# A change to a kernel

A Trainium2 kernel in raw Bass. Each change is traced through the code before it is run; then its result is given, and at the end why.

## The inputs

From the reference program:

~~~python
kernel_name = 'mk_recurrent_d1_jaxref_r8_d03f1b'
_drawn_inputs = setup_inputs
def setup_inputs(seed: int=0):
    np.random.seed(seed)
    _w = jnp.asarray
    def _L0_attn_setup():
        import jax, jax.numpy as jnp
        import numpy as np
        B, SQ, H = (2, 256, 256)
        NH = 16
        HN = H // NH
        key = jax.random.key(seed)
        ks = jax.random.split(key, 6)
        query = jax.random.normal(ks[0], (B, SQ, H), dtype=jnp.float32)
        k_in = jax.random.normal(ks[1], (B, SQ, H), dtype=jnp.float32)
        v_in = jax.random.normal(ks[2], (B, SQ, H), dtype=jnp.float32)
        Wqkv = jax.random.normal(ks[3], (3 * H, H), dtype=jnp.float32) * (1.0 / np.sqrt(H))
        Wproj = jax.random.normal(ks[4], (H, H), dtype=jnp.float32) * (1.0 / np.sqrt(H))
        bproj = jnp.zeros((H,), dtype=jnp.float32)
        return {'query': query, 'key': k_in, 'value': v_in, 'Wqkv': Wqkv, 'Wproj': Wproj, 'bproj': bproj}
    _L0_attn_in = _L0_attn_setup()
    def _L0_ffn_setup():
        import jax, jax.numpy as jnp
        import numpy as np
        L, N, E, H, K = (256, 8, 256, 1024, 8)
        key = jax.random.key(seed)
        ks = jax.random.split(key, 6)
        return {'x': jax.random.normal(ks[0], (L, N, E), dtype=jnp.float32), 'proj1': jax.random.normal(ks[1], (H, E), dtype=jnp.float32) * 0.02, 'proj1_bias': jax.random.normal(ks[2], (H,), dtype=jnp.float32) * 0.02, 'proj2': jax.random.normal(ks[3], (E, H), dtype=jnp.float32) * 0.02, 'proj2_bias': jax.random.normal(ks[4], (E,), dtype=jnp.float32) * 0.02, 'gate_w': jax.random.normal(ks[5], (E, K), dtype=jnp.float32)}
    _L0_ffn_in = _L0_ffn_setup()
    _d = {'L0_attn_query': _L0_attn_in['query'], 'L0_attn_key': _L0_attn_in['key'], 'L0_attn_value': _L0_attn_in['value'], 'L0_attn_Wqkv': _L0_attn_in['Wqkv'], 'L0_attn_Wproj': _L0_attn_in['Wproj'], 'L0_attn_bproj': _L0_attn_in['bproj'], 'L0_ffn_proj1': _L0_ffn_in['proj1'], 'L0_ffn_proj1_bias': _L0_ffn_in['proj1_bias'], 'L0_ffn_proj2': _L0_ffn_in['proj2'], 'L0_ffn_proj2_bias': _L0_ffn_in['proj2_bias'], 'L0_ffn_gate_w': _L0_ffn_in['gate_w']}
    _x0 = _d['L0_attn_query']
    _d['L0_attn_query'] = jax.random.normal(jax.random.fold_in(jax.random.key(seed), 1), (4, 256, 256), dtype=_x0.dtype)
    del _x0
    return _d
def setup_inputs(seed=0):
    import zlib
    import numpy as np
    out = dict(_drawn_inputs(seed))
    spreads = {'L0_attn_bproj': (0.0, 2.0)}
    factors = {'L0_attn_Wqkv': 6.253,
     'L0_attn_Wproj': 6.218,
     'L0_ffn_proj1': 5.661,
     'L0_ffn_proj1_bias': 8.0,
     'L0_ffn_proj2': 4.859,
     'L0_ffn_proj2_bias': 8.0}
    for name, (base, spread) in spreads.items():
        noise = np.random.default_rng([zlib.crc32(name.encode()), seed]).standard_normal(out[name].shape)
        drawn = base * np.exp(spread * noise) if base else spread * noise
        out[name] = jnp.asarray(drawn.astype(out[name].dtype))
    for name, factor in factors.items():
        out[name] = (out[name] * factor).astype(out[name].dtype)
    return out
~~~

## The kernel

This version passes the check below.

~~~python
import concourse.bass as bass
from concourse import mybir
from contextlib import ExitStack
B, SQ, E = 4, 256, 256
NH, HN = 16, 16
F = 1024
P = 128
TOK = B * SQ
TT = TOK // P
HALF = TOK // 2
KC = E // P
FC = F // P
EPS = 1e-5
SCALE = HN ** -0.5
HP = NH // 2
GROUPS = B * 4
STK = 48
STM = STK + 2
WARM = 5
AHEAD = 6
BURST = 3
VW = HN + 1
PAIRS = [(j, b) for half in range(2) for j in range(HP // 2) for b in (2 * half, 2 * half + 1)]
def build_order():
    order = [("XT", 0), ("XT", 1)] + [("QK", 0, i) for i in range(4)]
    order += [("XT", 2), ("XT", 3)] + [("QK", 1, i) for i in range(4)]
    order += [("V", 0, p) for p in range(2)]
    order += [("F1", n) for n in range(FC)]
    order += [("V", 1, p) for p in range(2)]
    ffn = [("F2", u, part) for u in range(TT) for part in range(4)]
    filler = [(s, 1) for s in ffn[:4 * TT // 2]] + [(("F1", n), 1.9) for n in range(FC, 2 * FC)]
    filler += [(s, 1) for s in ffn[4 * TT // 2:4 * TT // 2 + AHEAD]]
    ffn = ffn[4 * TT // 2 + AHEAD:]
    bursts = [range(n, min(n + BURST, 2 * len(PAIRS))) for n in range(0, 2 * len(PAIRS), BURST)]
    share = sum(w for _, w in filler) / len(bursts)
    at, turn = 0, [[], []]
    for n, burst in enumerate(bursts):
        while filler and at < (n + 1) * share - 0.5:
            step, w = filler.pop(0)
            order.append(step)
            at += w
        order += [("MT", j) for j in turn.pop(0) if j < 2] + [("S", u) for u in burst]
        turn.append([PAIRS[u // 2][0] for u in burst if u % 2 and PAIRS[u // 2][1] == B - 1])
    assert not filler
    order.append(ffn.pop(0))
    for g in range(GROUPS):
        j, b = divmod(g, B)
        order += [("ST", 2 * g), ("ST", 2 * g + 1)]
        if g >= 1:
            order.append(("PV", g - 1))
        if g <= 1:
            order += [("GATE", 2 * g), ("GATE", 2 * g + 1)]
        if g >= 1 and (j == 0 or b <= 1):
            order.append(ffn.pop(0))
        if g in (1, 2):
            order.append(("MT", g + 1))
        if g == GROUPS - 2:
            order.append(("GATE", TT - 1))
        if b == 3:
            order.append(("TURN", 0, j))
        if b == 1 and j >= 1:
            order.append(("TURN", 1, j - 1))
        if b >= 2 and j >= 1:
            u = 2 * (j - 1) + b - 2
            if g < GROUPS - 1:
                order += [("PJ", u, 0), ("PJ", u, 1), ("FIN", u)]
            else:
                order += [("PJ", u, 0), ("PV", g), ("PJ", u, 1)]
    assert not ffn
    return order + [("PJ", 6, 0), ("PJ", 7, 0), ("TURN", 1, 3), ("FIN", 5), ("PJ", 6, 1), ("FIN", 6),
                    ("PJ", 7, 1), ("FIN", 7)]
def layer_kernel(nc, x, wqkv, w1, b1, w2, b2, wp, bp, out):
    f32, f32r = mybir.dt.float32, mybir.dt.float32r
    ALU, ACT, AX = mybir.AluOpType, mybir.ActivationFunctionType, mybir.AxisListType
    order = build_order()
    def steps(*kinds):
        return [s for s in order if s[0] in kinds]
    ctx = ExitStack()
    with ctx:
        def sem(name):
            return ctx.enter_context(nc.semaphore(name))
        slab = 53184
        arena = ctx.enter_context(nc.sbuf_tensor("arena", [P, slab], f32))
        base = nc.sbuf_base - slab * 4
        used = [0]
        def at(name, shape, dtype, where=None):
            size = 4
            for n in shape[1:]:
                size *= n
            if where is None:
                where = used[0]
                used[0] += (size + 31) // 32 * 32
                assert used[0] <= slab * 4, (name, used[0])
            return nc.alloc_sbuf_tensor_at(name, shape, dtype, offset=base + where)
        KB = 1024
        hT_at = used[0]
        hTh = at("hTh", [P, FC, HALF], f32r)
        hTl_at = used[0]
        hTl = at("hTl", [P, FC, HALF], f32r)
        hG = at("hG", [P, FC, HALF], f32, hTl_at)
        xs = at("xs", [P, TT, E], f32, hT_at)
        stage_at = used[0]
        stage = at("stage", [P, 2, 4, 2, HALF], f32r)
        PT = at("PT", [P, 4, 2, 2, SQ], f32, stage_at)
        ctxn = at("ctxn", [P, KC, SQ], f32, stage_at + 16 * KB)
        ctxT = at("ctxT", [P, KC, SQ], f32, stage_at + 18 * KB)
        wph = at("wph", [P, KC, E], f32r, stage_at + 20 * KB)
        wpl = at("wpl", [P, KC, E], f32r, stage_at + 22 * KB)
        cTh = at("cTh", [P, 2, KC, SQ], f32r, stage_at + 24 * KB)
        cTl = at("cTl", [P, 2, KC, SQ], f32r, stage_at + 28 * KB)
        qs = at("qs", [P, HP, TOK], f32r)
        ks = at("ks", [P, HP, TOK], f32r)
        xTh_at = used[0]
        xTh = at("xTh", [P, KC, TOK], f32r)
        xTl_at = used[0]
        xTl = at("xTl", [P, KC, TOK], f32r)
        xb = at("xb", [P, TT, E], f32, xTh_at)
        fin = at("fin", [P, 4, E], f32, xTl_at)
        bg = at("bg", [P, 2, E], f32, xTl_at + 4 * KB)
        w1h = at("w1h", [P, KC, F], f32r)
        w1l_at = used[0]
        w1l = at("w1l", [P, KC, F], f32r)
        w1_raw = at("w1_raw", [P, KC, F], f32, w1l_at)
        w2h = at("w2h", [P, FC, E], f32r)
        w2l_at = used[0]
        w2l = at("w2l", [P, FC, E], f32r)
        w2_raw = at("w2_raw", [P, FC, E], f32, w2l_at)
        wps = at("wps", [P, KC, E], f32)
        wq_at = used[0]
        wqh = at("wqh", [P, 3, KC, E], f32r)
        wql_at = used[0]
        wql = at("wql", [P, 3, KC, E], f32r)
        wqkv_raw = at("wqkv_raw", [P, 3, KC, E], f32, wql_at)
        gate = at("gate", [P, TT, E], f32, wq_at)
        th = at("th", [P, 4, E], f32, wq_at + 8 * KB)
        VA = at("VA", [P, TT, NH, VW], f32)
        ident = at("ident", [P, P], f32)
        th_more = at("th_more", [P, E], f32)
        warm = at("warm", [P, HALF // 2], f32, stage_at)
        cd_at = used[0]
        cd = at("cd", [P, 2, SQ], f32)
        ones = at("ones", [2, SQ], f32, cd_at)
        b1s = at("b1s", [P, FC], f32)
        b2s = at("b2s", [P, E], f32)
        bps = at("bps", [P, E], f32)
        stats = at("stats", [P, TT, 6], f32)
        mv = at("mv", [P, TT, 2], f32)
        veps = at("veps", [P, TT], f32)
        mhalf = at("mhalf", [P, TT], f32)
        rstd = at("rstd", [P, TT], f32)
        negm = at("negm", [P, HP // 2, 2, 2, 2, B], f32)
        mm = at("mm", [2 * HP * 2, 2, 2, P], f32r)
        rc = at("rc", [P, 2, SQ // 32], f32)
        bank = ctx.enter_context(nc.psum_tensor("bank", [P, 8, HALF], f32))
        x_in = [sem(f"x_in{b}") for b in range(B)]
        wqkv_in = [sem(f"wqkv_in{c}") for c in range(3)]
        w1_in, w2_in, wp_in, bias_in = (sem(n) for n in ("w1_in", "w2_in", "wp_in", "bias_in"))
        x_again = sem("x_again")
        stored = [sem(f"stored{u}") for u in range(TT)]
        ident_set, ident_ready, ones_ready, va_ones, mhalf_set = (
            sem(n) for n in ("ident_set", "ident_ready", "ones_ready", "va_ones", "mhalf_set"))
        wqkv_hi, wqkv_lo, w1_hi, w1_lo, w2_hi, w2_lo = (
            sem(n) for n in ("wqkv_hi", "wqkv_lo", "w1_hi", "w1_lo", "w2_hi", "w2_lo"))
        stats_done, mv_done, veps_done, rstd_done, xn_done = (
            sem(n) for n in ("stats_done", "mv_done", "veps_done", "rstd_done", "xn_done"))
        xt_made, xt_hi, xt_lo = sem("xt_made"), sem("xt_hi"), sem("xt_lo")
        qk_made, qk_hi, qk_lo = sem("qk_made"), sem("qk_hi"), sem("qk_lo")
        v_made, v_out, f1_made, gelu_done = sem("v_made"), sem("v_out"), sem("f1_made"), sem("gelu_done")
        h_hi, h_lo, warm_set = sem("h_hi"), sem("h_lo"), sem("warm_set")
        stacked = [sem(f"stacked{h}") for h in range(2)]
        ones_rows = sem("ones_rows")
        s_made, max_done, st_made, exp_done = sem("s_made"), sem("max_done"), sem("st_made"), sem("exp_done")
        mt_made, m_hi, m_lo = sem("mt_made"), sem("m_hi"), sem("m_lo")
        m_rows = [sem(f"m_rows{j}") for j in range(HP // 2)]
        pv_made, cd_out, rc_done, norm_done = (sem(n) for n in ("pv_made", "cd_out", "rc_done", "norm_done"))
        turned, ct_hi, ct_lo, wp_hi, wp_lo = (sem(n) for n in ("turned", "ct_hi", "ct_lo", "wp_hi", "wp_lo"))
        f2_made, b2_half, yh_done, th_done, gate_done, bg_done, xb_done = (
            sem(n) for n in ("f2_made", "b2_half", "yh_done", "th_done", "gate_done", "bg_done", "xb_done"))
        pj_made, gated, fin_done = sem("pj_made"), sem("gated"), sem("fin_done")
        first_s = order.index(("S", 0))
        ring = ("QK", "V", "F1", "MT")
        def banks():
            home, free, taken, turn, count = {}, {}, {}, 0, {}
            for n, s in enumerate(order):
                kind = s[0]
                if kind in ("GATE", "TURN", "FIN") or (kind == "F2" and s[2] > 0) or (kind == "PJ" and s[2] > 0):
                    continue
                count[kind] = count.get(kind, 0) + 1
                if kind == "XT":
                    home[s] = (2 * (s[1] % 2), 2 * (s[1] % 2) + 1)
                elif kind == "S":
                    home[s] = (2 * (s[1] % 3), 2 * (s[1] % 3) + 1)
                elif kind == "ST":
                    home[s] = (4, 5) if s[1] % 2 == 0 else (0, 1)
                elif kind == "PV":
                    home[s] = (2 + s[1] % 2,)
                elif s[:2] == ("PJ", TT - 2):
                    home[s] = (4,)
                elif kind == "F2" and s[1] >= TT // 2:
                    home[s] = (7 - s[1] % 2,)
                elif s == ("MT", 0) or (kind in ring and kind != "MT") or kind == "F2":
                    home[s] = (5 + turn % 3,) if n < first_s and kind != "F2" else (6 + turn % 2,)
                    turn += 1
                elif kind == "MT" or s[:2] == ("PJ", TT - 1):
                    home[s] = (6,)
                else:
                    home[s] = (7,)
                free[s] = list(dict.fromkeys(taken[k] for k in home[s] if k in taken))
                done = {"XT": xt_lo, "QK": qk_lo, "V": v_out, "F1": gelu_done, "F2": yh_done, "MT": m_lo, "S": max_done,
                        "ST": exp_done, "PV": cd_out, "PJ": gated}[kind]
                for k in home[s]:
                    taken[k] = (done, count[kind] * (KC if kind == "XT" else 1))
            return home, free
        home, free = banks()
        def bank_of(*s):
            return bank[:, home[s][0], :]
        def th_of(u):
            return th[:, u % 5, :] if u % 5 < 4 else th_more[:]
        def scores_of(*s):
            return bank[:, home[s][0]:home[s][0] + 2, :].rearrange("p a (q c) -> p a q c", q=2)
        block = ctx.enter_context(nc.Block())
        @block.sync
        def _(sp):
            x_t = x.rearrange("(b p t) e -> p b (t e)", p=P, t=2)
            out_t = out.rearrange("(b p t) e -> p b t e", p=P, t=2)
            for b in range(2):
                sp.dma_start(xs[:, 2 * b:2 * b + 2, :], x_t[:, b, :]).then_inc(x_in[b], 16)
            for c in range(3):
                sp.dma_start(wqkv_raw[:, c], wqkv[c]).then_inc(wqkv_in[c], 16)
            for b in range(2, B):
                sp.dma_start(xs[:, 2 * b:2 * b + 2, :], x_t[:, b, :]).then_inc(x_in[b], 16)
            sp.dma_start(w1_raw[:], w1).then_inc(w1_in, 16)
            sp.dma_start(w2_raw[:], w2).then_inc(w2_in, 16)
            for m in range(4):
                for odd in range(2):
                    row, src = 32 * m + HN * odd, 4 * HN * odd + HN * m
                    sp.dma_start(wps[row:row + HN], wp[src:src + HN]).then_inc(wp_in, 16)
            sp.wait_ge(ones_ready, 1)
            for par in range(2):
                sp.dma_start(ks[64 * par + STK:64 * par + STM, :, :].bitcast(f32)
                             .rearrange("p h (b t) -> p (h b) t", t=SQ),
                             ones[0:2, None, :].to_broadcast([2, HP * B, SQ])).then_inc(ones_rows, 16)
            for h in range(2):
                cols = slice(h * HALF, (h + 1) * HALF)
                for i in range(4):
                    stack, parts = (qs, (0, 0, 1)) if i < 2 else (ks, (0, 1, 0))
                    sp.wait_ge(qk_hi, 4 * h + i + 1)
                    sp.wait_ge(qk_lo, 4 * h + i + 1)
                    for n, part in enumerate(parts):
                        row = 64 * (i % 2) + n
                        sp.dma_start(stack[row:row + STK:3, :, cols].bitcast(f32),
                                     stage[:, h, i, part, :].bitcast(f32)).then_inc(stacked[h], 16)
            for j in range(HP // 2):
                if j == 2:
                    sp.wait_ge(f1_made, 2 * FC)
                    sp.dma_start(xb[:].rearrange("p (b t) e -> p b (t e)", t=2), x_t).then_inc(x_again, 16)
                sp.wait_ge(m_hi, j + 1)
                sp.wait_ge(m_lo, j + 1)
                for qt in range(2):
                    for part in range(2):
                        rows = qs[STK + part:P:64, 2 * j:2 * j + 2, :].rearrange("a h (b q t) -> a (h b) q t", q=2, t=P)
                        sp.dma_start(rows[:, :, qt, :].bitcast(f32),
                                     mm[qt * NH:(qt + 1) * NH, j % 2, part, :].bitcast(f32)).then_inc(m_rows[j], 16)
            for u in range(TT):
                sp.wait_ge(fin_done, u + 1)
                sp.dma_start(out_t[:, u // 2, u % 2, :],
                             fin[:, u % 4, :]).then_inc(stored[u], 16)
            for u in range(TT):
                sp.wait_ge(stored[u], 16)
        @block.gpsimd
        def _(pool):
            nc.gpsimd.memset(mhalf[:], -0.5).then_inc(mhalf_set, 1)
            nc.gpsimd.memset(ident[:], 0.0).then_inc(ident_set, 1)
            pool.wait_ge(ident_set, 1)
            nc.gpsimd.affine_select(out=ident[:], in_=ident[:], compare_op=ALU.not_equal, fill=1.0, base=0,
                                    pattern=[[-1, P]], channel_multiplier=1).then_inc(ident_ready, 1)
            nc.gpsimd.memset(ones[:], 1.0).then_inc(ones_ready, 1)
            nc.gpsimd.memset(VA[:, :, :, HN:VW], 1.0).then_inc(va_ones, 1)
            def rsqrt(b):
                pool.wait_ge(veps_done, b + 1)
                nc.gpsimd.tensor_tensor(rstd[:, 2 * b:2 * b + 2], veps[:, 2 * b:2 * b + 2],
                                        mhalf[:, 2 * b:2 * b + 2], ALU.pow).then_inc(rstd_done, 1)
            pool.wait_ge(mhalf_set, 1)
            rsqrt(0)
            rsqrt(1)
            for c in range(3):
                pool.wait_ge(wqkv_hi, c + 1)
                nc.gpsimd.tensor_tensor(wql[:, c], wqkv_raw[:, c], wqh[:, c].bitcast(f32),
                                        ALU.subtract).then_inc(wqkv_lo, 1)
            rsqrt(2)
            rsqrt(3)
            for kc in range(KC):
                pool.wait_ge(w1_hi, kc + 1)
                nc.gpsimd.tensor_tensor(w1l[:, kc, :], w1_raw[:, kc, :], w1h[:, kc, :].bitcast(f32),
                                        ALU.subtract).then_inc(w1_lo, 1)
            for q in range(2):
                pool.wait_ge(w2_hi, q + 1)
                fs = slice(4 * q, 4 * q + 4)
                nc.gpsimd.tensor_tensor(w2l[:, fs, :], w2_raw[:, fs, :], w2h[:, fs, :].bitcast(f32),
                                        ALU.subtract).then_inc(w2_lo, 1)
            for n in range(2 * FC):
                pool.wait_ge(h_hi, n + 1)
                nc.gpsimd.tensor_tensor(hTl[:, n % FC, :], hG[:, n % FC, :], hTh[:, n % FC, :].bitcast(f32),
                                        ALU.subtract).then_inc(h_lo, 1)
            pool.wait_ge(wp_hi, 1)
            nc.gpsimd.tensor_tensor(wpl[:], wps[:], wph[:].bitcast(f32), ALU.subtract).then_inc(wp_lo, 1)
            pool.wait_ge(x_again, 16)
            pool.wait_ge(bias_in, 48)
            for u in range(TT):
                pool.wait_ge(gate_done, u + 1)
                if u >= 2:
                    pool.wait_ge(xb_done, u - 1)
                nc.gpsimd.tensor_tensor(bg[:, u % 2, :], gate[:, u, :], bps[:], ALU.mult).then_inc(bg_done, 1)
                pool.wait_ge(bg_done, u + 1)
                nc.gpsimd.tensor_tensor(xb[:, u, :], xb[:, u, :], bg[:, u % 2, :], ALU.add).then_inc(xb_done, 1)
        @block.scalar
        def _(act):
            act.dma_start(b1s[:], b1).then_inc(bias_in, 16)
            act.dma_start(b2s[:], b2.to_broadcast([P, E])).then_inc(bias_in, 16)
            act.dma_start(bps[:], bp.to_broadcast([P, E])).then_inc(bias_in, 16)
            act.wait_ge(warm_set, 1)
            nc.scalar.activation(rc[0:1, 0, 0:1], warm[0:1, 0:1], ACT.Gelu)
            def split_wqkv(c):
                act.wait_ge(wqkv_in[c], 16)
                nc.scalar.activation(wqh[:, c], wqkv_raw[:, c], ACT.Copy).then_inc(wqkv_hi, 1)
            split_wqkv(0)
            split_wqkv(1)
            n_qk = n_v = n_f1 = n_mt = 0
            for s in order:
                if s[0] == "XT":
                    b = s[1]
                    act.wait_ge(xt_made, b + 1)
                    for kc in range(KC):
                        nc.scalar.activation(xTh[:, kc, b * SQ:(b + 1) * SQ], bank[:, home[("XT", b)][kc], 0:SQ],
                                             ACT.Copy).then_inc(xt_hi, 1)
                    if b == 0:
                        split_wqkv(2)
                elif s[0] == "QK":
                    h, i = s[1:]
                    act.wait_ge(qk_made, n_qk + 1)
                    nc.scalar.activation(stage[:, h, i, 0, :], bank_of(*s), ACT.Copy,
                                         scale=SCALE if i < 2 else 1.0).then_inc(qk_hi, 1)
                    n_qk += 1
                    if n_qk in (5, 6):
                        act.wait_ge(w1_in, 16)
                        kc = n_qk - 5
                        nc.scalar.activation(w1h[:, kc, :], w1_raw[:, kc, :], ACT.Copy).then_inc(w1_hi, 1)
                    if n_qk == 8:
                        act.wait_ge(w2_in, 16)
                        for q in range(2):
                            fs = slice(4 * q, 4 * q + 4)
                            nc.scalar.activation(w2h[:, fs, :], w2_raw[:, fs, :], ACT.Copy).then_inc(w2_hi, 1)
                elif s[0] == "V":
                    h, p = s[1:]
                    act.wait_ge(v_made, n_v + 1)
                    tt = 4 * h + 2 * p
                    nc.scalar.activation(VA[:, tt:tt + 2, :, 0:HN],
                                         bank_of(*s).rearrange("p (t n d) -> p t n d", t=2, d=HN),
                                         ACT.Copy).then_inc(v_out, 1)
                    n_v += 1
                elif s[0] == "F1":
                    f = s[1] % FC
                    if n_f1 == 0:
                        act.wait_ge(bias_in, 48)
                        act.wait_ge(xt_made, B)
                    if n_f1 == FC:
                        act.wait_ge(wp_in, 128)
                        act.wait_ge(stacked[1], 192)
                        nc.scalar.activation(wph[:], wps[:], ACT.Copy).then_inc(wp_hi, 1)
                        act.wait_ge(f2_made, TT // 2)
                    act.wait_ge(f1_made, n_f1 + 1)
                    nc.scalar.activation(hG[:, f, :], bank_of(*s), ACT.Gelu,
                                         bias=b1s[:, f:f + 1]).then_inc(gelu_done, 1)
                    n_f1 += 1
                    act.wait_ge(gelu_done, n_f1)
                    nc.scalar.activation(hTh[:, f, :], hG[:, f, :], ACT.Copy).then_inc(h_hi, 1)
                elif s[0] == "MT":
                    if s[1] >= 2:
                        act.wait_ge(m_rows[s[1] - 2], 64)
                    act.wait_ge(mt_made, n_mt + 1)
                    nc.scalar.activation(mm[:, s[1] % 2, 0, :], bank_of(*s)[0:2 * HP * 2, 0:P], ACT.Copy).then_inc(m_hi, 1)
                    n_mt += 1
                elif s[0] == "ST":
                    w = s[1]
                    act.wait_ge(st_made, w + 1)
                    if w < 4:
                        act.wait_ge(stacked[0], 192)
                    if w >= 4:
                        act.wait_ge(pv_made, (w - 4) // 2 + 1)
                    nc.scalar.activation(PT[:, w % 4], scores_of(*s), ACT.Exp).then_inc(exp_done, 1)
                elif s[0] == "F2" and s[2] == 3:
                    u = s[1]
                    act.wait_ge(yh_done, u + 1)
                    if u >= 5:
                        act.wait_ge(gate_done, u - 4)
                    nc.scalar.activation(th_of(u), gate[:, u, :], ACT.Tanh).then_inc(th_done, 1)
                elif s[0] == "TURN":
                    kc, j = s[1:]
                    act.wait_ge(turned, KC * j + kc + 1)
                    if j >= 2:
                        act.wait_ge(pj_made, 2 * (j - 1))
                    nc.scalar.activation(cTh[:, j % 2, kc, :], ctxT[:, kc, :], ACT.Copy).then_inc(ct_hi, 1)
        @block.vector
        def _(dve):
            def norm_stats(b):
                dve.wait_ge(x_in[b], 16)
                for t in (2 * b, 2 * b + 1):
                    nc.vector.bn_stats(stats[:, t, :], xs[:, t, :]).then_inc(stats_done, 1)
                for t in (2 * b, 2 * b + 1):
                    dve.wait_ge(stats_done, t + 1)
                    nc.vector.bn_aggr(mv[:, t, :], stats[:, t, :]).then_inc(mv_done, 1)
                dve.wait_ge(mv_done, 2 * b + 2)
                nc.vector.tensor_scalar_add(veps[:, 2 * b:2 * b + 2], mv[:, 2 * b:2 * b + 2, 1],
                                            EPS).then_inc(veps_done, 1)
            def norm_apply(b):
                dve.wait_ge(rstd_done, b + 1)
                for t in (2 * b, 2 * b + 1):
                    nc.vector.tensor_scalar(xs[:, t, :], xs[:, t, :], mv[:, t, 0:1], rstd[:, t:t + 1],
                                            ALU.subtract, ALU.mult).then_inc(xn_done, 1)
            def finish_gate(u):
                dve.wait_ge(yh_done, u + 1)
                dve.wait_ge(th_done, u + 1)
                nc.vector.scalar_tensor_tensor(gate[:, u, :], th_of(u), 1.0, gate[:, u, :],
                                               ALU.add, ALU.mult).then_inc(gate_done, 1)
            nc.vector.memset(warm[:], 0.0).then_inc(warm_set, 1)
            norm_stats(0)
            norm_stats(1)
            norm_apply(0)
            norm_apply(1)
            n_qk = n_mt = 0
            for s in order:
                if s[0] == "XT":
                    b = s[1]
                    cols = slice(b * SQ, (b + 1) * SQ)
                    for kc in range(KC):
                        dve.wait_ge(xt_hi, KC * b + kc + 1)
                        nc.vector.tensor_tensor(xTl[:, kc, cols], bank[:, home[("XT", b)][kc], 0:SQ],
                                                xTh[:, kc, cols].bitcast(f32), ALU.subtract).then_inc(xt_lo, 1)
                    if b == 1:
                        norm_stats(2)
                        norm_stats(3)
                elif s[0] == "QK":
                    h, i = s[1:]
                    dve.wait_ge(qk_hi, n_qk + 1)
                    nc.vector.scalar_tensor_tensor(stage[:, h, i, 1, :], bank_of(*s),
                                                   SCALE if i < 2 else 1.0, stage[:, h, i, 0, :].bitcast(f32),
                                                   ALU.mult, ALU.subtract).then_inc(qk_lo, 1)
                    n_qk += 1
                    if n_qk <= 2:
                        norm_apply(n_qk + 1)
                elif s == ("F1", 4):
                    dve.wait_ge(bias_in, 48)
                    nc.vector.tensor_scalar(b2s[:], b2s[:], 0.5, None, ALU.mult).then_inc(b2_half, 1)
                elif s[0] == "S":
                    j, b = PAIRS[s[1] // 2]
                    dve.wait_ge(s_made, s[1] + 1)
                    nc.vector.tensor_reduce(negm[:, j, :, :, s[1] % 2, b].rearrange("p q a -> p a q"), scores_of(*s),
                                            axis=AX.X, op=ALU.max, negate=True).then_inc(max_done, 1)
                elif s[0] == "MT":
                    dve.wait_ge(m_hi, n_mt + 1)
                    nc.vector.tensor_tensor(mm[:, s[1] % 2, 1, :], bank_of(*s)[0:2 * HP * 2, 0:P],
                                            mm[:, s[1] % 2, 0, :].bitcast(f32), ALU.subtract).then_inc(m_lo, 1)
                    n_mt += 1
                elif s[0] == "PV":
                    g = s[1]
                    j, b = divmod(g, B)
                    kc, odd = divmod(b, 2)
                    dve.wait_ge(pv_made, g + 1)
                    if g == 0:
                        dve.wait_ge(stacked[1], 192)
                    if g >= 2:
                        dve.wait_ge(norm_done, g - 1)
                    nc.vector.transpose(cd[:, g % 2, :], bank_of(*s)[:, 0:SQ]).then_inc(cd_out, 1)
                    tv = cd[:, g % 2, :].rearrange("p (c r) -> p c r", r=32)
                    dve.wait_ge(cd_out, g + 1)
                    nc.vector.reciprocal(rc[:, g % 2], tv[:, :, HN]).then_inc(rc_done, 1)
                    dve.wait_ge(rc_done, g + 1)
                    if j >= 1:
                        dve.wait_ge(turned, KC * (j - 1) + kc + 1)
                    nc.vector.tensor_tensor(
                        ctxn[:, kc, :].rearrange("p (c r) -> p c r", r=32)[:, :, HN * odd:HN * (odd + 1)],
                        tv[:, :, 0:HN], rc[:, g % 2, :, None].to_broadcast([P, SQ // 32, HN]),
                        ALU.mult).then_inc(norm_done, 1)
                    if odd:
                        dve.wait_ge(norm_done, g + 1)
                        if j >= 1:
                            dve.wait_ge(ct_lo, KC * (j - 1) + kc + 1)
                        nc.vector.transpose(ctxT[:, kc, :], ctxn[:, kc, :]).then_inc(turned, 1)
                elif s[0] == "F2" and s[2] == 3:
                    u = s[1]
                    if u == 0:
                        dve.wait_ge(b2_half, 1)
                        dve.wait_ge(v_made, 4)
                    dve.wait_ge(f2_made, u + 1)
                    nc.vector.scalar_tensor_tensor(gate[:, u, :], bank_of("F2", u, 0)[:, 0:E], 0.5, b2s[:],
                                                   ALU.mult, ALU.add).then_inc(yh_done, 1)
                    if u > TT // 2:
                        finish_gate(u - 1)
                elif s[0] == "GATE":
                    finish_gate(s[1])
                elif s[0] == "TURN":
                    kc, j = s[1:]
                    dve.wait_ge(ct_hi, KC * j + kc + 1)
                    nc.vector.tensor_tensor(cTl[:, j % 2, kc, :], ctxT[:, kc, :],
                                            cTh[:, j % 2, kc, :].bitcast(f32), ALU.subtract).then_inc(ct_lo, 1)
                elif s[0] == "PJ" and s[2] == KC - 1:
                    u = s[1]
                    dve.wait_ge(pj_made, u + 1)
                    dve.wait_ge(gate_done, u + 1)
                    if u >= 4:
                        dve.wait_ge(stored[u - 4], 16)
                    nc.vector.tensor_tensor(fin[:, u % 4, :], bank_of("PJ", u, 0)[:, 0:E], gate[:, u, :],
                                            ALU.mult).then_inc(gated, 1)
                elif s[0] == "FIN":
                    u = s[1]
                    dve.wait_ge(gated, u + 1)
                    dve.wait_ge(xb_done, u + 1)
                    nc.vector.tensor_tensor(fin[:, u % 4, :], fin[:, u % 4, :], xb[:, u, :], ALU.add).then_inc(fin_done, 1)
        @block.tensor
        def _(pe):
            def product(dst, lhs, rhs, chunks, first=True, last=True, rhs_hi=None, lhs_lo=None, rhs_lo=None,
                        passes=((0, 0), (1, 0), (0, 1))):
                todo = [(kc, a, b) for a, b in passes for kc in chunks]
                for n, (kc, a, b) in enumerate(todo):
                    if rhs_hi and (a, b) == (0, 0):
                        pe.wait_ge(rhs_hi[0], rhs_hi[1] + n + 1)
                    if rhs_lo and (a, b) == (0, 1):
                        pe.wait_ge(rhs_lo[0], rhs_lo[1] + n - 2 * len(chunks) + 1)
                    if lhs_lo and (a, b, kc) == (1, 0, chunks[0]):
                        pe.wait_ge(*lhs_lo)
                    m = nc.tensor.matmul(dst, lhs(kc, a), rhs(kc, b), start=first and n == 0,
                                         stop=last and n == len(todo) - 1)
                return m
            def wait_free(s):
                for done, value in free[s]:
                    pe.wait_ge(done, value)
            def warm_up():
                for _ in range(WARM):
                    nc.tensor.matmul(bank[:, 7, 0:HALF // 2], warm[:, 0:P], warm[:], start=True, stop=True)
            pe.wait_ge(warm_set, 1)
            warm_up()
            pe.wait_ge(ident_ready, 1)
            for s in order:
                if s[0] == "XT":
                    b = s[1]
                    wait_free(s)
                    for t in range(2):
                        pe.wait_ge(xn_done, 2 * b + t + 1)
                        for kc in range(KC):
                            last = nc.tensor.transpose(bank[:, home[("XT", b)][kc], 0:SQ][:, t * P:(t + 1) * P],
                                                       xs[:, 2 * b + t, kc * P:(kc + 1) * P], ident[:])
                    last.then_inc(xt_made, 1)
                elif s[0] == "QK":
                    h, i = s[1:]
                    pe.wait_ge(wqkv_hi, i // 2 + 1)
                    wait_free(s)
                    cuts = [(0, SQ), (1, SQ)] if (h, i) == (0, 0) else [(h, HALF)]
                    for n, width in cuts:
                        cols = slice(n * width, (n + 1) * width)
                        seen = KC * (cols.stop // SQ - 1)
                        last = product(bank_of(*s)[:, n * width % HALF:n * width % HALF + width],
                                       lambda kc, a: (wqh, wql)[a][:, i // 2, kc, (i % 2) * P:(i % 2 + 1) * P],
                                       lambda kc, a: (xTh, xTl)[a][:, kc, cols], range(KC),
                                       rhs_hi=(xt_hi, seen), lhs_lo=(wqkv_lo, i // 2 + 1), rhs_lo=(xt_lo, seen))
                    last.then_inc(qk_made, 1)
                elif s[0] == "V":
                    h, p = s[1:]
                    pe.wait_ge(wqkv_lo, 3)
                    wait_free(s)
                    for t in range(2):
                        c = (4 * h + 2 * p + t) * P
                        last = product(bank_of(*s)[:, t * E:(t + 1) * E],
                                       lambda kc, a: (xTh, xTl)[a][:, kc, c:c + P],
                                       lambda kc, a: (wqh, wql)[a][:, 2, kc, :], range(KC))
                    last.then_inc(v_made, 1)
                elif s[0] == "F1":
                    h, f = divmod(s[1], FC)
                    pe.wait_ge(w1_hi, 2)
                    wait_free(s)
                    product(bank_of(*s),
                            lambda kc, a: (w1h, w1l)[a][:, kc, f * P:(f + 1) * P],
                            lambda kc, a: (xTh, xTl)[a][:, kc, h * HALF:(h + 1) * HALF], range(KC),
                            lhs_lo=(w1_lo, 2)).then_inc(f1_made, 1)
                elif s[0] == "S":
                    j, b = PAIRS[s[1] // 2]
                    hp = 2 * j + s[1] % 2
                    if s[1] in (0, B * HP // 2):
                        pe.wait_ge(stacked[b // 2], 192)
                    wait_free(s)
                    for qt in range(2):
                        for par in range(2):
                            rows = slice(64 * par, 64 * par + STK)
                            c = b * SQ + qt * P
                            last = nc.tensor.matmul(scores_of(*s)[:, par, qt, :], qs[rows, hp, c:c + P],
                                                    ks[rows, hp, b * SQ:(b + 1) * SQ], start=True, stop=True)
                    last.then_inc(s_made, 1)
                elif s[0] == "MT":
                    j = s[1]
                    pe.wait_ge(max_done, 2 * (PAIRS.index((j, B - 1)) + 1))
                    wait_free(s)
                    nc.tensor.transpose(bank_of(*s)[0:2 * HP * 2, 0:P], negm[:, j].rearrange("p q a h b -> p (q a h b)"),
                                        ident[:]).then_inc(mt_made, 1)
                elif s[0] == "ST":
                    j, b = divmod(s[1] // 2, B)
                    hp = 2 * j + s[1] % 2
                    if b == 0 and s[1] % 2 == 0:
                        pe.wait_ge(m_rows[j], 64)
                        pe.wait_ge(ones_rows, 32)
                    wait_free(s)
                    for kt in range(2):
                        for par in range(2):
                            rows = slice(64 * par, 64 * par + STM)
                            c = b * SQ + kt * P
                            last = nc.tensor.matmul(scores_of(*s)[:, par, kt, :], ks[rows, hp, c:c + P],
                                                    qs[rows, hp, b * SQ:(b + 1) * SQ], start=True, stop=True)
                    last.then_inc(st_made, 1)
                elif s[0] == "F2":
                    u, part = s[1:]
                    fs = range(2 * part, 2 * part + 2)
                    c = (u % 4) * P
                    pe.wait_ge(h_lo, FC * (u // 4) + fs[-1] + 1)
                    if part == 0:
                        pe.wait_ge(w2_lo, 2)
                        wait_free(s)
                    m = product(bank_of("F2", u, 0)[:, 0:E],
                                lambda fc, a: (hTh, hTl)[a][:, fc, c:c + P],
                                lambda fc, a: (w2h, w2l)[a][:, fc, :], fs, first=part == 0, last=part == 3)
                    if part == 3:
                        m.then_inc(f2_made, 1)
                elif s[0] == "PV":
                    g = s[1]
                    j, b = divmod(g, B)
                    pe.wait_ge(exp_done, 2 * g + 2)
                    if g == 0:
                        pe.wait_ge(v_out, 4)
                        pe.wait_ge(va_ones, 1)
                        pe.wait_ge(gelu_done, 2 * FC)
                    wait_free(s)
                    for kt in range(2):
                        for m in range(4):
                            w = 2 * g + m // 2
                            last = nc.tensor.matmul(bank_of(*s)[32 * m:32 * m + VW, 0:SQ], VA[:, 2 * b + kt, 4 * j + m, :],
                                                    PT[:, w % 4, m % 2, kt, :], start=(kt == 0), stop=(kt == 1))
                    last.then_inc(pv_made, 1)
                elif s[0] == "PJ":
                    u, kc = s[1:]
                    j, qt = divmod(u, 2)
                    pe.wait_ge(ct_hi, KC * j + kc + 1)
                    if u == 0:
                        pe.wait_ge(wp_lo, 1)
                    if kc == 0:
                        wait_free(s)
                    last = product(bank_of("PJ", u, 0)[:, 0:E],
                                   lambda k, a: (cTh, cTl)[a][:, j % 2, k, qt * P:(qt + 1) * P],
                                   lambda k, a: (wph, wpl)[a][:, k, :], range(kc, kc + 1),
                                   first=kc == 0, last=kc == KC - 1, lhs_lo=(ct_lo, KC * j + kc + 1),
                                   passes=((0, 0), (0, 1), (1, 0)))
                    if kc == KC - 1:
                        last.then_inc(pj_made, 1)
def kernel(**inputs):
    import numpy as np
    import concourse.bacc as bacc
    from concourse.bass_utils import run_bass_kernel_spmd
    a = {n: np.asarray(v) for n, v in inputs.items()}
    x = a["L0_attn_query"].reshape(TOK, E)
    w = a["L0_attn_Wqkv"].reshape(2, 2, 4, 3, HN, E)
    qk = w[:, :, :, 0:2].transpose(3, 1, 4, 2, 0, 5).reshape(2 * E, E)
    v = w[:, :, :, 2].transpose(2, 0, 1, 3, 4).reshape(E, E)
    def chunks(wt):
        return np.ascontiguousarray(wt.reshape(-1, P, wt.shape[1]).transpose(1, 0, 2))
    arrays = {
        "x": x,
        "wqkv": np.stack([chunks(c.T) for c in (qk[:E], qk[E:], v)]),
        "w1": chunks(a["L0_ffn_proj1"].T),
        "b1": np.ascontiguousarray(a["L0_ffn_proj1_bias"].reshape(FC, P).T),
        "w2": chunks(a["L0_ffn_proj2"].T),
        "b2": a["L0_ffn_proj2_bias"].reshape(1, E),
        "wp": chunks(a["L0_attn_Wproj"].T),
        "bp": a["L0_attn_bproj"].reshape(1, E),
    }
    nc = bacc.Bacc("TRN2", target_bir_lowering=False, num_devices=1)
    f32 = mybir.dt.float32
    args = [nc.dram_tensor(n, v.shape, f32, kind="ExternalInput").ap() for n, v in arrays.items()]
    out = nc.dram_tensor("out", (TOK, E), f32, kind="ExternalOutput").ap()
    layer_kernel(nc, *args, out)
    r = run_bass_kernel_spmd(nc, [arrays], core_ids=[0])
    return r.results[0]["out"].reshape(B, SQ, E)
~~~

## The check

Each version is built for the chip and then run in the instruction-level simulator with its race detector on. The run must end, and the outputs must be finite and agree with the reference within bounds. A version can fail by a data race, a semaphore race, a deadlock, NaN or inf, wrong values, a read of memory that it has not written, or a refusal by the build. The simulator fills memory that was never written with NaN and refuses most reads of bytes that still belong to an earlier tile.

## Change 1, to the kernel above

~~~diff
--- before.py
+++ after.py
@@ -48,12 +48,12 @@
         order += [("ST", 2 * g), ("ST", 2 * g + 1)]
         if g >= 1:
             order.append(("PV", g - 1))
-        if g <= 1:
-            order += [("GATE", 2 * g), ("GATE", 2 * g + 1)]
+        if g in (0, 2, 3, 4, 5, 6, 7):
+            order.append(("GATE", max(g - 1, 0)))
+        if g in (1, 2):
+            order.append(("MT", g + 1))
         if g >= 1 and (j == 0 or b <= 1):
             order.append(ffn.pop(0))
-        if g in (1, 2):
-            order.append(("MT", g + 1))
         if g == GROUPS - 2:
             order.append(("GATE", TT - 1))
         if b == 3:
@@ -198,6 +198,8 @@
                     home[s] = (4,)
                 elif kind == "F2" and s[1] >= TT // 2:
                     home[s] = (7 - s[1] % 2,)
+                elif s == ("MT", 2):
+                    home[s] = (7,)
                 elif s == ("MT", 0) or (kind in ring and kind != "MT") or kind == "F2":
                     home[s] = (5 + turn % 3,) if n < first_s and kind != "F2" else (6 + turn % 2,)
                     turn += 1
@@ -494,8 +496,6 @@
                     dve.wait_ge(f2_made, u + 1)
                     nc.vector.scalar_tensor_tensor(gate[:, u, :], bank_of("F2", u, 0)[:, 0:E], 0.5, b2s[:],
                                                    ALU.mult, ALU.add).then_inc(yh_done, 1)
-                    if u > TT // 2:
-                        finish_gate(u - 1)
                 elif s[0] == "GATE":
                     finish_gate(s[1])
                 elif s[0] == "TURN":
~~~

### Trace

1. The hunks.
   - `build_order`: GATE steps move from g = 0, 1 to g = 0 and 2..7. MT 2 and MT 3 now precede the F2 step of g = 1, 2.
   - `banks`: `("MT", 2)` gets home bank 7 instead of 6, which alters `free` for MT 2, MT 3 and F2 6.
   - VectorE: `finish_gate(u - 1)` after F2 u's `yh_done` is removed. This touches `gate`, `th`, `th_more` and `gate_done`.

2. Is every gate finished once, in ascending order? `max(g - 1, 0)` over g = 0,2,3,4,5,6,7 gives 0,1,2,3,4,5,6. The unchanged line at g = 14 gives 7. The removed block supplied 4, 5, 6 (at F2 5, 6, 7), now supplied at g = 5, 6, 7. `gate_done` still reaches u + 1 with gate u; closed.

3. Where do F2 steps fall? The filler takes 16 + 6 steps, ending with (5,1), and (5,2) precedes g = 0. Pops in the loop: g=1 (5,3), g=2 (6,0), g=3 (6,1), g=4 (6,2), g=5 (6,3), g=8 (7,0), g=9 (7,1), g=12 (7,2), g=13 (7,3). The pop condition is unchanged, so `assert not ffn` holds.

4. Can `finish_gate` wait for a later producer? It needs `yh_done` and `th_done` at u + 1. GATE 4 at g=5 uses F2 4 from the filler; GATE 5 at g=6 uses (5,3) from g=1; GATE 6 at g=7 uses (6,3) from g=5; GATE 7 at g=14 uses (7,3) from g=13. All producers come earlier in both engines' walks.

5. Does ScalarE's tanh overwrite a live `th` slot, or block? `u >= 5` waits `gate_done, u - 4`. Tanh 5 (g=1) reuses slot 0 and needs count 1, from GATE 0 at g=0. Tanh 6 (g=5) reuses slot 1 and needs 2, from GATE 1 at g=2. Tanh 7 (g=13) needs 3, from GATE 2 at g=3. Slots 3 and `th_more` are not reused. Since VectorE reaches each gate before the F2 step in question, neither a cycle nor an overwrite arises.

6. Consumers of `gate_done`: PJ 0 at g=6 needs 1, PJ 1 at g=7 needs 2 and count 7 is reached there; PJ 4 at g=14 needs 5. PJ 7 comes after the loop and needs 8, met at g=14. GpSimd walks u with `gate_done, u + 1`; FIN 0 at g=6 needs only `xb_done` 1 from it. Its wait for `gate_done` u + 1 needs only gates that come before FIN u in VectorE's order, so later gates only delay it.

7. Does MT 2 overwrite an open accumulation? F2 5 lives in bank 7 - 1 = 6, and (5,3) is still pending when MT 2 issues at g=1. MT 2 is now in bank 7, so bank 6's partial sum and bits stay untouched. The Trainium skill (PSUM) confines a first matmul's clearing to the written bank and quadrants, so bank 7 is separate.

8. What holds bank 7 then? F2 4 (7 - 0 = 7) completed in the filler. `free` gives the last recorded occupant: F2 4's `(yh_done, 5)`, or the count of any later ring occupant from the unchanged prefix; both are produced before g=0. MT 2 records `(m_lo, 3)`. F2 (6,0) at g=2 waits for it: VectorE's MT 2 step at g=1 waits `m_hi` 3, then increments `m_lo` to 3. Thus both readers finish before TensorE rewrites bank 7, which also answers the collision warning between different engines on one bank and quadrant.

9. MT 3 at g=2 takes bank 6. F2 5 is its last occupant, with `(yh_done, 6)`. TensorE issued (5,3) at g=1 and VectorE evacuates it at g=1. F2 7 (g=8) then waits `m_lo` 4. PJ 0 in bank 7 waits `yh_done` 7 from F2 6, complete at g=5; PJ 7 in bank 6 waits `yh_done` 8.

10. Is there a cycle across the moved MT steps? The MT 2 transpose waits `max_done` 2·14 = 28, MT 3 waits 32; all S steps precede. ScalarE waits `m_rows[0]` then `m_rows[1]` at 64, produced by SP's j = 0, 1 iterations from earlier MT 0, 1. SP's j = 2 `f1_made` wait of 16 is met in the filler. Walk of g=1: TensorE ST 2, 3, PV 0, MT 2, F2(5,3); ScalarE Exp 2, 3, mm 2, tanh 5; VectorE PV 0, `m_lo`, yh 5. Each wait points back or to the same step of an engine that has not passed it.

11. Is `mm` safe? The high half is rewritten only after `m_rows[s[1] - 2]` is 64, all four DMAs landed. The low half follows `m_hi`, which comes after that wait. Parity slots are unchanged, and `n_mt` follows order 0,1,2,3.

12. New adjacency on VectorE: PV, GATE, MT. `finish_gate` reads `gate` after an explicit `yh_done` wait, so same-engine visibility does not rest on order. Its `gate[:, u, :]` write follows tanh's read through `th_done`.

13. No fault was found. The riskiest new access is MT 2 in bank 7 with F2 6 behind it, closed by `free[s]` recording `m_lo` 3 and by `wait_free(s)` at part 0. The forecast is a pass.

Verdict before the run: it passes the check (chance of passing: 95 in 100).

### Result

The version passed the check. It also gave the right result on a Trainium2 chip.

## Why change 1 passed

A near version failed with a data race:

~~~text
RaceCondition: Single-core race (core 0)
WRITE(gate_78) without proper synchronization with prior op READ(gate_78) which is Pool instruction #41, but this WRITE is only synchronized with Pool instructions through #37.
Prior Instruction I-284 :  PL TensorTensor wait:S[gate_done]>=2 out=[dt.float32@bg_67_set+256:[[512, 128], [1, 256]]] in=[dt.float32@gate_78_set+256:[[2048, 128], [1, 256]], dt.float32@bps_88_set:[[256, 128], [1, 256]]] op=AluOpType.mult  update:S[bg_done]++1
[cut]
~~~

From that version to this one:

~~~diff
--- before.py
+++ after.py
@@ -49,5 +49,5 @@
         if g >= 1:
             order.append(("PV", g - 1))
-        if g in (0, 2, 3, 4):
+        if g in (0, 2, 3, 4, 5, 6, 7):
             order.append(("GATE", max(g - 1, 0)))
         if g in (1, 2):
@@ -497,6 +497,4 @@
                     nc.vector.scalar_tensor_tensor(gate[:, u, :], bank_of("F2", u, 0)[:, 0:E], 0.5, b2s[:],
                                                    ALU.mult, ALU.add).then_inc(yh_done, 1)
-                    if u > TT // 2:
-                        finish_gate(u - 1)
                 elif s[0] == "GATE":
                     finish_gate(s[1])
~~~

The easiest break is the identity behind `gate_done`. It is a bare count, yet GpSimd takes `pool.wait_ge(gate_done, u + 1)` as "gate u is finished" and then reads `gate[:, u, :]`. That holds only if VectorE finishes gates in ascending order. This is a rule of the code.

Here all eight come from GATE steps. g = 0, 2, 3, 4, 5, 6, 7 give gates 0 to 6 through `max(g - 1, 0)`, and g = 14 gives gate 7.

The near version had GATE steps only at g = 0, 2, 3, 4 and 14 and kept `if u > TT // 2: finish_gate(u - 1)`. `("F2", 5, 3)` falls at g = 1, so VectorE finished gate 0, then gate 4, and only then gate 1 at g = 2. Gate 4's increment brought `gate_done` to 2. The message shows the released read: `wait:S[gate_done]>=2`, `gate_78_set+256`, the slice of gate 1. The racing write is likely `finish_gate(1)`, whose instruction is not printed.

In the kernel before the change, the same `finish_gate(u - 1)` was safe. GATE 0 to 3 stood at g = 0 and 1, and at g = 1 they preceded the F2 step, so gate 4 came fifth. Deleting the block and adding g = 5, 6, 7 restores that order. The bank move also holds: MT 2 uses bank 7 while F2 5 is open in bank 6.

The trace in hindsight. The forecast was right. Step 2 decided it: gates finish once each, 0 to 6 and then 7, and step 6 pairs this with GpSimd's `gate_done, u + 1`. The recount agrees on the F2 pops (last one `(7,3)` at g = 13), on `max_done` 28 and 32, on `m_lo` 3 and 4, and on banks 6 and 7. Step 8 left bank 7's last occupant open with "or the count of any later ring occupant"; the printed `build_order` settles it as F2 4, since MT 0 and MT 1 are both issued before F2 4 ends and MT 1 sits in bank 6. Step 13 ranked MT 2 as riskiest, while the near run broke on gate order. The simulator found no race in the moved MT steps.

To carry over. When steps that increment one counting semaphore are moved or split between two places in the code, list the merged order in which the engine issues them and check that count n still means item n for every reader that indexes by the count.
